# A change to a kernel

A Trainium2 kernel in Tile for eight cores. Each change is traced through the code before it is run; then its result is given, and at the end why.

## The inputs

From the reference program:

~~~python
kernel_name = 'mk_seq_preln_d1_jaxref_r4_ae2892'
~~~

The reference program's inputs, by name, type and shape, before any split over the cores:

~~~text
L0_attn_x: bfloat16 [16, 1024, 256]
L0_attn_W_omega: bfloat16 [256, 256]
L0_attn_b_omega: bfloat16 [256]
L0_attn_log_scale: bfloat16 [256]
L0_attn_ln_gamma: bfloat16 [1024]
L0_attn_ln_beta: bfloat16 [1024]
L0_attn_W1: bfloat16 [512, 1024]
L0_attn_b1: bfloat16 [512]
L0_attn_W2: bfloat16 [256, 512]
L0_attn_b2: bfloat16 [256]
L0_ffn_W1: bfloat16 [1024, 256]
L0_ffn_b1: bfloat16 [1024]
L0_ffn_W2: bfloat16 [256, 1024]
L0_ffn_b2: bfloat16 [256]
~~~

## The kernel

This version passes the check below.

~~~python
import numpy as np
import ml_dtypes
import concourse.bass as bass
import concourse.tile as tile
from concourse import mybir
from concourse.libnrt import (
    PhysicalAddress,
    get_dma_mask_from_physical,
    logical_to_physical_core_id,
)
BF = mybir.dt.bfloat16
F32 = mybir.dt.float32
I32 = mybir.dt.int32
I16 = mybir.dt.int16
ACT = mybir.ActivationFunctionType
ALU = mybir.AluOpType
PSUM = bass.MemoryType.PSUM
S = 1024
D = 256
EPS = 1e-5
TURN = 65536.0
SIN_SCALE = float(np.float32(2 * np.pi / TURN * (1 - 4e-7)))
CORES = 8
GROUPS = [
    (0, 0, 256),
    (0, 256, 384),
    (0, 640, 384),
    (1, 0, 384),
    (1, 384, 384),
    (1, 768, 256),
]
def input_shard_spec():
    every = ("core_a", "core_b", "hbm")
    return {
        "L0_attn_x": (every, None, None),
        "L0_attn_W1": (("core_a", "core_b"), None),
        "L0_attn_b1": (("core_a", "core_b"),),
        "L0_attn_W2": (every, None),
    }
def kernel(tc, ins, outs):
    nc = tc.nc
    out = outs[0]
    x = ins["L0_attn_x"]
    v, s, g, pe = nc.vector, nc.scalar, nc.gpsimd, nc.tensor
    pos = np.arange(1, S + 1, dtype=np.float64)
    ps = 1.0 / np.sqrt(pos)
    rows_np = np.stack([np.sqrt((pos - 1) / pos), ps]).astype(np.float32)
    tok = np.stack(
        [np.sqrt(pos) / 1024, ps / 1024, ps * ps / 1024, np.sqrt(pos), ps, ps], axis=-1
    )
    tok_np = tok.reshape(8, 128, 6).transpose(1, 0, 2).astype(np.float32).copy()
    rows_d = nc.inline_tensor(rows_np, name="rows_c")
    tok_d = nc.inline_tensor(tok_np, name="tok_c")
    id_d = nc.inline_tensor(np.eye(128, dtype=ml_dtypes.bfloat16), name="ident_c")
    from contextlib import ExitStack
    with ExitStack() as st:
        cp = st.enter_context(tc.tile_pool(name="consts", bufs=1))
        wn = st.enter_context(tc.tile_pool(name="wnat", bufs=1))
        sp = st.enter_context(tc.tile_pool(name="work", bufs=2))
        sm = st.enter_context(tc.tile_pool(name="small", bufs=3))
        po = st.enter_context(tc.tile_pool(name="outp", bufs=1))
        pmm = st.enter_context(tc.tile_pool(name="pmm", bufs=3, space=PSUM))
        ptr = st.enter_context(tc.tile_pool(name="ptr", bufs=1, space=PSUM))
        ptk = st.enter_context(tc.tile_pool(name="ptk", bufs=2, space=PSUM))
        pom = st.enter_context(tc.tile_pool(name="pom", bufs=2, space=PSUM))
        xt = {}
        def load_x(gi, eng):
            b, t0, n = GROUPS[gi]
            k = n // 128
            t = cp.tile([128, k, D], BF, name=f"x{gi}")
            eng.dma_start(
                out=t[:], in_=x[b, t0 : t0 + n, :].rearrange("(i p) d -> p i d", p=128)
            )
            xt[gi] = t
        pid = nc.sync.partition_id()
        load_x(0, nc.sync)
        wo_n = wn.tile([128, 2, 256], BF, name="wo_n")
        s.dma_start(
            out=wo_n[:], in_=ins["L0_attn_W_omega"].rearrange("(h p) d -> p h d", p=128)
        )
        def colvec(name, k, eng):
            t = wn.tile([128, k], BF, name=f"cv_{name}")
            eng.dma_start(out=t[:], in_=ins[name].rearrange("(k p) -> p k", p=128))
            return t
        ls_c = colvec("L0_attn_log_scale", 2, s)
        bo_c = colvec("L0_attn_b_omega", 2, s)
        ident = cp.tile([128, 128], BF, name="ident")
        nc.sync.dma_start(out=ident[:], in_=id_d[:, :])
        half = pid % 2
        w1_n = wn.tile([128, 2, 512], BF, name="w1_n")
        ga_r = wn.tile([128, 2, 512], BF, name="ga_r")
        be_r = wn.tile([128, 2, 512], BF, name="be_r")
        for q in range(2):
            ks = bass.ds((half if q == 0 else 1 - half) * 512, 512)
            nc.sync.dma_start(out=w1_n[:, q, :], in_=ins["L0_attn_W1"][:, ks])
            for t, nm in ((ga_r, "L0_attn_ln_gamma"), (be_r, "L0_attn_ln_beta")):
                nc.sync.dma_start(out=t[:, q, :], in_=ins[nm][ks].partition_broadcast(128))
        tokc = cp.tile([128, 8, 6], F32, name="tokc")
        nc.sync.dma_start(out=tokc[:], in_=tok_d[:, :, :])
        ratio = cp.tile([128, S], F32, name="ratio")
        btab = cp.tile([128, 2, S], F32, name="btab")
        nc.sync.dma_start(
            out=btab[:, 1, :256], in_=rows_d[1:2, :256].partition_broadcast(128)
        )
        f1_n = wn.tile([128, 2048], BF, name="f1_n")
        nc.sync.dma_start(
            out=f1_n[:].rearrange("p (m k) -> p m k", m=8),
            in_=ins["L0_ffn_W1"].rearrange("(p m) k -> p m k", p=128),
        )
        f2_n = wn.tile([128, 2048], BF, name="f2_n")
        nc.sync.dma_start(
            out=f2_n[:].rearrange("p (m k) -> p m k", m=2),
            in_=ins["L0_ffn_W2"].rearrange("(p m) k -> p m k", p=128),
        )
        b1_c = wn.tile([128, 1], BF, name="b1_c")
        s.dma_start(out=b1_c[:], in_=ins["L0_attn_b1"].rearrange("(p o) -> p o", o=1))
        w2_n = wn.tile([32, 512], BF, name="w2_n")
        s.dma_start(out=w2_n[:], in_=ins["L0_attn_W2"][:, :])
        f_n = wn.tile([128, 2, 256], BF, name="f_n")
        nc.sync.dma_start(
            out=f_n[:, 0, :], in_=ins["L0_ffn_W1"][bass.ds(pid * 128, 128), :]
        )
        nc.sync.dma_start(
            out=f_n[:, 1, :].rearrange("p (h k) -> p h k", h=2),
            in_=ins["L0_ffn_W2"].rearrange("(h p) k -> p h k", p=128)[
                :, :, bass.ds(pid * 128, 128)
            ],
        )
        nc.sync.dma_start(out=ratio[:, :256], in_=rows_d[0:1, :256].partition_broadcast(128))
        load_x(1, nc.sync)
        b2r = cp.tile([128, 256], BF, name="b2r")
        s.dma_start(out=b2r[:], in_=ins["L0_attn_b2"][:].partition_broadcast(128))
        nc.sync.dma_start(
            out=btab[:, 1, 256:], in_=rows_d[1:2, 256:].partition_broadcast(128)
        )
        nc.sync.dma_start(out=ratio[:, 256:], in_=rows_d[0:1, 256:].partition_broadcast(128))
        fb1_r = wn.tile([8, 128], BF, name="fb1_r")
        nc.sync.dma_start(out=fb1_r[:], in_=ins["L0_ffn_b1"].rearrange("(k p) -> k p", p=128))
        fb2r = cp.tile([128, 256], BF, name="fb2r")
        nc.sync.dma_start(out=fb2r[:], in_=ins["L0_ffn_b2"][:].partition_broadcast(128))
        for gi in range(2, len(GROUPS)):
            load_x(gi, nc.sync)
        ones_b = cp.tile([128, 1], BF, name="ones_b")
        v.memset(ones_b[:], 1.0)
        ones_f = cp.tile([128, 128], F32, name="ones_f")
        v.memset(ones_f[:], 1.0)
        halfpi = cp.tile([128, 1], F32, name="halfpi")
        v.memset(halfpi[:], float(np.pi / 2))
        mhalf = cp.tile([128, 8], F32, name="mhalf")
        v.memset(mhalf[:], -0.5)
        w = {}
        els = cp.tile([128, 2], F32, name="els")
        bvec = cp.tile([128, 2], F32, name="bvec")
        w1x = wn.tile([128, 1152], BF, name="w1x")
        g.memset(w1x[:, 1024:], 0.0)
        FW, F1O, F2O, W2O = 1280, 640, 896, 1152
        pay = cp.tile([128, FW], BF, name="pay")
        wcat = cp.tile([128, CORES, FW], BF, name="wcat")
        def transpose_blocks(dst_evac, blocks, width):
            t = pmm.tile([128, 1024], BF, name="tr", tag="mm")
            for off, n, src in blocks:
                pe.transpose(t[:, off : off + n], src, ident[:n, :n])
            dst_evac(t[:, :width])
        def prep_vec():
            s.activation(els[:], ls_c[:], ACT.Exp)
            v.tensor_scalar(
                out=els[:], in0=els[:], scalar1=float(TURN / (2 * np.pi)), scalar2=None,
                op0=ALU.mult,
            )
            v.tensor_tensor(out=bvec[:], in0=els[:], in1=bo_c[:], op=ALU.mult)
        def prep_btab(a, b):
            for h in range(2):
                g.tensor_scalar(
                    out=btab[:, h, a:b], in0=btab[:, 1, a:b], scalar1=bvec[:, h : h + 1],
                    scalar2=0.0, op0=ALU.mult, op1=ALU.add,
                )
        def prep_wo():
            wo_s = wn.tile([128, 2, 256], BF, name="wo_s")
            for h in range(2):
                v.tensor_scalar(
                    out=wo_s[:, h, :], in0=wo_n[:, h, :], scalar1=els[:, h : h + 1],
                    scalar2=None, op0=ALU.mult,
                )
            woT = cp.tile([128, 2, 256], BF, name="woT")
            transpose_blocks(
                lambda p: s.copy(out=woT[:].rearrange("p a b -> p (a b)"), in_=p),
                [
                    (kd * 256 + e * 128, 128, wo_s[:, e, kd * 128 : (kd + 1) * 128])
                    for kd in range(2)
                    for e in range(2)
                ],
                512,
            )
            w["woT"] = woT
        def prep_w1():
            sums = wn.tile([128, 4], F32, name="sums")
            junk = wn.tile([128, 1024], BF, name="junk1")
            flat = lambda t: t[:].rearrange("p q k -> p (q k)")
            v.scalar_tensor_tensor(
                out=w1x[:, :1024], in0=flat(w1_n), scalar=1.0, in1=flat(ga_r),
                op0=ALU.mult, op1=ALU.mult, accum_out=sums[:, 0:1],
            )
            v.scalar_tensor_tensor(
                out=junk[:], in0=flat(w1_n), scalar=1.0, in1=flat(be_r),
                op0=ALU.mult, op1=ALU.mult, accum_out=sums[:, 1:2],
            )
            v.tensor_scalar(
                out=sums[:, 2:3], in0=sums[:, 0:1], scalar1=1.0 / 1024, scalar2=None, op0=ALU.mult
            )
            v.tensor_scalar(
                out=w1x[:, :512], in0=w1x[:, :512], scalar1=sums[:, 2:3], scalar2=None,
                op0=ALU.subtract,
            )
            v.tensor_tensor(out=sums[:, 3:4], in0=sums[:, 1:2], in1=b1_c[:], op=ALU.add)
            v.tensor_copy(out=w1x[:, 1024:1025], in_=sums[:, 3:4])
            v.tensor_tensor(
                out=w1x[:, 1025:1026], in0=sums[:, 3:4], in1=w1x[:, 1024:1025], op=ALU.subtract
            )
        def prep_w1_tr():
            transpose_blocks(
                lambda p: s.copy(out=pay[:, :F1O], in_=p),
                [
                    (j * 128, 128, w1x[:, k * 128 : (k + 1) * 128])
                    for j, k in enumerate((0, 1, 2, 3, 8))
                ],
                F1O,
            )
        asum = wn.tile([128, 2], F32, name="asum")
        fq = wn.tile([128, 2, 256], BF, name="fq")
        def prep_abs1():
            ajunk = wn.tile([128, 2048], BF, name="ajunk")
            s.activation(ajunk[:], f1_n[:], ACT.Abs, accum_out=asum[:, 0:1])
        def prep_abs2():
            v.tensor_reduce(
                out=asum[:, 1:2], in_=f2_n[:], axis=mybir.AxisListType.X, op=ALU.add,
                apply_absolute_value=True,
            )
        def prep_quant():
            aps = ptr.tile([128, 4], F32, name="aps", tag="tr")
            pe.matmul(aps[:, 0:2], ones_f[:], asum[:], start=True, stop=True)
            th = wn.tile([128, 4], F32, name="th")
            c = 0.5 / float(1024 * 256)
            for q, sg in enumerate((1.0, -1.0)):
                v.tensor_scalar(
                    out=th[:, 2 * q : 2 * q + 2], in0=aps[:, 0:2], scalar1=sg * c,
                    scalar2=sg * 0.5 * EPS, op0=ALU.mult, op1=ALU.add,
                )
            lo = wn.tile([128, 2, 256], BF, name="qlo")
            hi = wn.tile([128, 2, 256], BF, name="qhi")
            for q in range(2):
                v.tensor_scalar(
                    out=hi[:, q, :], in0=f_n[:, q, :], scalar1=th[:, q : q + 1], scalar2=None,
                    op0=ALU.is_gt,
                )
                v.tensor_scalar(
                    out=lo[:, q, :], in0=f_n[:, q, :], scalar1=th[:, 2 + q : 3 + q],
                    scalar2=None, op0=ALU.is_lt,
                )
            v.tensor_tensor(out=fq[:], in0=hi[:], in1=lo[:], op=ALU.subtract)
        def prep_f_tr():
            transpose_blocks(
                lambda p: s.copy(out=pay[:, F1O:], in_=p),
                [(q * 128, 128, fq[:, q // 2, (q % 2) * 128 :][:, :128]) for q in range(4)]
                + [(512 + k * 32, 32, w2_n[:, k * 128 : (k + 1) * 128]) for k in range(4)],
                FW - F1O,
            )
        def gather_weights():
            inc = cc.remote_dma_broadcast_einops(
                wcat[:], pay[:], remote_sem=cc.sems[NG], repeat="R p f -> S p R f"
            )
            cc.wait_inc(cc.sems[NG], inc, acquire=[wcat[:]])
        def prep_bias():
            cps = ptr.tile([128, 16], F32, name="cps", tag="tr")
            for m in range(4):
                pe.matmul(
                    cps[:, m : m + 1], wcat[:, 2 * m, 512:F1O], ones_b[:],
                    start=True, stop=True,
                )
            c1 = cp.tile([128, 4], F32, name="c1")
            v.tensor_copy(out=c1[:], in_=cps[:, :4])
            w["c1"] = c1
        def prep_fb1():
            t = pmm.tile([128, 1024], BF, name="tr", tag="mm")
            pe.transpose(t[:, :8], fb1_r[:], ident[:8, :8])
            fb1 = cp.tile([128, 8], F32, name="fb1")
            v.tensor_copy(out=fb1[:], in_=t[:, :8])
            w["fb1"] = fb1
        G = {gi: {} for gi in range(len(GROUPS))}
        NG = len(GROUPS)
        LAST = NG - 1
        def dims(gi):
            b, t0, N = GROUPS[gi]
            return t0, N, N // 128, t0 // 128
        def a_ln(gi):
            t0, N, k, i0 = dims(gi)
            xg = xt[gi]
            bst = sm.tile([128, 4, 6], F32, name="bst", tag="bst")
            mv = sm.tile([128, 4, 2], F32, name="mv", tag="mv")
            for i in range(k):
                v.bn_stats(out=bst[:, i, :], in_=xg[:, i, :])
            for i in range(k):
                v.bn_aggr(out=mv[:, i, :], in_=bst[:, i, :])
            sc = sm.tile([128, 8, 4], F32, name="sc", tag="sc")
            ve, rstd, rp, nmean, r1, nb2, v1, t1 = (sc[:, j, :k] for j in range(8))
            mean, var = mv[:, :k, 0], mv[:, :k, 1]
            g.tensor_scalar(out=ve, in0=var, scalar1=1.0, scalar2=EPS, op0=ALU.mult, op1=ALU.add)
            g.tensor_tensor(out=rstd, in0=ve, in1=mhalf[:, :k], op=ALU.pow)
            v.tensor_scalar(out=nmean, in0=mean, scalar1=-1.0, scalar2=None, op0=ALU.mult)
            G[gi].update(r1=r1, nb2=nb2, v1=v1, t1=t1, rstd=rstd, rp=rp, nmean=nmean, var=var)
        def a_xp(gi):
            t0, N, k, i0 = dims(gi)
            xg, q = xt[gi], G[gi]
            e = v if gi == 0 else g
            e.tensor_tensor(out=q["rp"], in0=q["rstd"], in1=tokc[:, i0 : i0 + k, 4], op=ALU.mult)
            xp = sp.tile([128, 4, D], BF, name="xp", tag="xp", bufs=2)
            for i in range(k):
                e.tensor_scalar(
                    out=xp[:, i, :], in0=xg[:, i, :], scalar1=q["nmean"][:, i : i + 1],
                    scalar2=q["rp"][:, i : i + 1], op0=ALU.add, op1=ALU.mult,
                )
            q["xp"] = xp
            r1, nb2, v1, t1, rstd, nmean, var = (
                q[n] for n in ("r1", "nb2", "v1", "t1", "rstd", "nmean", "var")
            )
            g.tensor_scalar(out=r1, in0=rstd, scalar1=1.0, scalar2=1.0, op0=ALU.mult, op1=ALU.add)
            g.tensor_tensor(out=nb2, in0=nmean, in1=rstd, op=ALU.mult)
            g.tensor_tensor(out=t1, in0=rstd, in1=rstd, op=ALU.mult)
            g.tensor_tensor(out=t1, in0=t1, in1=var, op=ALU.mult)
            g.tensor_scalar(out=v1, in0=t1, scalar1=0.25, scalar2=EPS, op0=ALU.mult, op1=ALU.add)
        def a_xres(gi):
            t0, N, k, i0 = dims(gi)
            xg, q = xt[gi], G[gi]
            xres = sp.tile([128, 4, D], BF, name="xres", tag="xres", bufs=3)
            for i in range(k):
                g.tensor_scalar(
                    out=xres[:, i, :], in0=xg[:, i, :], scalar1=q["r1"][:, i : i + 1],
                    scalar2=q["nb2"][:, i : i + 1], op0=ALU.mult, op1=ALU.add,
                )
                g.tensor_tensor(out=xres[:, i, :], in0=xres[:, i, :], in1=b2r[:], op=ALU.add)
            q["xres"] = xres
        def a_tr(gi):
            t0, N, k, i0 = dims(gi)
            xp = G[gi]["xp"]
            xpT = sp.tile([128, 2, 512], BF, name="xpT", tag="xpT")
            tp = ptr.tile([128, 2, 512], BF, name="tp", tag="tr")
            for i in range(k):
                for h in range(2):
                    pe.transpose(
                        tp[:, h, i * 128 : (i + 1) * 128], xp[:, i, h * 128 : (h + 1) * 128], ident[:]
                    )
            s.copy(out=xpT[:, :, :N], in_=tp[:, :, :N])
            G[gi]["xpT"] = xpT
        def a_om(gi, h):
            t0, N, k, i0 = dims(gi)
            xpT = G[gi]["xpT"]
            if h == 0:
                G[gi]["phi"] = sp.tile([128, 2, 512], I32, name="phi", tag="phi")
            phi = G[gi]["phi"]
            if True:
                om = pom.tile([128, 512], F32, name="om", tag="om")
                for kd in range(2):
                    pe.matmul(
                        om[:, :N], w["woT"][:, kd, h * 128 : (h + 1) * 128], xpT[:, kd, :N],
                        start=kd == 0, stop=kd == 1,
                    )
                init = 0.0
                if t0:
                    pN = GROUPS[gi - 1][2]
                    init = G[gi - 1]["phi"][:, h, pN - 1 : pN]
                v.tensor_tensor_scan(
                    phi[:, h, :N], btab[:, h, t0 : t0 + N], om[:, :N], init, ALU.add, ALU.add
                )
        def a_sin(gi):
            t0, N, k, i0 = dims(gi)
            phi = G[gi]["phi"]
            low = phi[:].bitcast(I16).rearrange("p h (n two) -> p h n two", two=2)[:, :, :N, 0]
            cs = sp.tile([128, 2, 2, 512], BF, name="cs", tag="cs")
            ab = sp.tile([128, 2, 512], F32, name="ab", tag="ab", bufs=1)
            s.activation(ab[:, :, :N], low, ACT.Abs)
            s.activation(cs[:, 0, :, :N], ab[:, :, :N], ACT.Sin, scale=-SIN_SCALE, bias=halfpi[:])
            s.activation(cs[:, 1, :, :N], low, ACT.Sin, scale=SIN_SCALE)
            G[gi]["cs"] = cs
        def a_cm(gi):
            t0, N, k, i0 = dims(gi)
            cs, xpT = G[gi]["cs"], G[gi]["xpT"]
            cm = sp.tile([128, 2, 2, 512], BF, name="cm", tag="cm")
            for j in range(2):
                v.tensor_tensor(
                    out=cm[:, j, :, :N], in0=cs[:, j, :, :N], in1=xpT[:, :, :N], op=ALU.mult
                )
            G[gi]["cm"] = cm
            G[gi]["Y"] = sp.tile([128, 2, 2, 512], BF, name="Y", tag="Y")
            G[gi]["Y2"] = sp.tile([128, 2, 2, 512], BF, name="Y2", tag="Y2", bufs=1)
        def a_y(gi, j):
            t0, N, k, i0 = dims(gi)
            cm, Y = G[gi]["cm"], G[gi]["Y"]
            for h in range(2):
                init = 0.0
                if t0:
                    pN = GROUPS[gi - 1][2]
                    init = G[gi - 1]["Y"][:, j, h, pN - 1 : pN]
                v.tensor_tensor_scan(
                    Y[:, j, h, :N], ratio[:, t0 : t0 + N], cm[:, j, h, :N], init, ALU.mult, ALU.add
                )
        def a_y2(gi, j):
            t0, N, k, i0 = dims(gi)
            s.activation(G[gi]["Y2"][:, j, :, :N], G[gi]["Y"][:, j, :, :N], ACT.Square)
        def a_ret(gi):
            t0, N, k, i0 = dims(gi)
            Y, cs = G[gi]["Y"], G[gi]["cs"]
            m1 = sp.tile([128, 2, 2, 512], BF, name="m1", tag="m1", bufs=1)
            m2 = sp.tile([128, 2, 2, 512], BF, name="m2", tag="m2", bufs=1)
            R = sp.tile([128, 2, 2, 512], BF, name="R", tag="R")
            f = lambda t: t.rearrange("p a b n -> p (a b) n")
            v.tensor_tensor(
                out=f(m1[:])[:, :, :N], in0=f(Y[:])[:, :, :N], in1=f(cs[:])[:, :, :N], op=ALU.mult
            )
            v.tensor_tensor(out=R[:, 0, :, :N], in0=m1[:, 0, :, :N], in1=m1[:, 1, :, :N], op=ALU.add)
            for j in range(2):
                v.tensor_tensor(
                    out=m2[:, j, :, :N], in0=Y[:, 1 - j, :, :N], in1=cs[:, j, :, :N], op=ALU.mult
                )
            v.tensor_tensor(out=R[:, 1, :, :N], in0=m2[:, 0, :, :N], in1=m2[:, 1, :, :N], op=ALU.subtract)
            G[gi]["R"] = R
        def a_stat(gi):
            t0, N, k, i0 = dims(gi)
            q = G[gi]
            cm, R, Y2 = q["cm"], q["R"], q["Y2"]
            ss = ptr.tile([128, 4, 4], F32, name="ss", tag="tr")
            for c, src in ((0, cm), (2, Y2), (1, R)):
                for i in range(k):
                    sl = slice(i * 128, (i + 1) * 128)
                    for u in range(4):
                        pe.matmul(
                            ss[:, i, c : c + 1], src[:, u // 2, u % 2, sl], ones_b[:],
                            start=u == 0, stop=u == 3,
                        )
            sb = sm.tile([128, 4, 8], F32, name="sb", tag="sb")
            v.tensor_tensor(out=sb[:, :k, 0:3], in0=ss[:, :k, 0:3], in1=tokc[:, i0 : i0 + k, 0:3], op=ALU.mult)
            v.tensor_tensor(out=sb[:, :k, 3], in0=sb[:, :k, 0], in1=sb[:, :k, 1], op=ALU.add)
            v.tensor_tensor(out=sb[:, :k, 5], in0=sb[:, :k, 2], in1=q["v1"], op=ALU.add)
            v.tensor_tensor(out=sb[:, :k, 4], in0=sb[:, :k, 3], in1=sb[:, :k, 3], op=ALU.mult)
            v.tensor_tensor(out=sb[:, :k, 5], in0=sb[:, :k, 5], in1=sb[:, :k, 4], op=ALU.subtract)
            g.tensor_tensor(out=sb[:, :k, 6], in0=sb[:, :k, 5], in1=mhalf[:, :k], op=ALU.pow)
            AB = sm.tile([128, 4, 2], BF, name="AB", tag="AB")
            for j in range(2):
                g.tensor_tensor(
                    out=AB[:, :k, j], in0=sb[:, :k, 6], in1=tokc[:, i0 : i0 + k, 3 + j], op=ALU.mult
                )
            q["AB"] = AB
        def a_rows(gi):
            t0, N, k, i0 = dims(gi)
            AB = G[gi]["AB"]
            rows = sp.tile([128, 2, 512], BF, name="rows", tag="rows", bufs=1)
            for j in range(2):
                rp_ = pmm.tile([128, 512], F32, name="rowp", tag="mm")
                for i in range(k):
                    pe.matmul(
                        rp_[:, i * 128 : (i + 1) * 128],
                        AB[:, i, j : j + 1].to_broadcast([128, 128]), ident[:],
                        start=True, stop=True,
                    )
                s.copy(out=rows[:, j, :N], in_=rp_[:, :N])
            G[gi]["rows"] = rows
        def a_cx(gi):
            t0, N, k, i0 = dims(gi)
            q = G[gi]
            rows = q["rows"]
            cx = sp.tile([128, 8, 512], BF, name="cx", tag="cx", bufs=2)
            for j, src in enumerate((q["cm"], q["R"])):
                v.tensor_tensor(
                    out=cx[:, 4 * j : 4 * j + 4, :N],
                    in0=src[:].rearrange("p a b n -> p (a b) n")[:, :, :N],
                    in1=rows[:, j : j + 1, :N].to_broadcast([128, 4, N]), op=ALU.mult,
                )
            q["cx"] = cx
        def m_w1(gi, m):
            t0, N, k, i0 = dims(gi)
            cx = G[gi]["cx"]
            if m == 0:
                G[gi]["h1"] = sp.tile([128, 4, 512], BF, name="h1", tag="h1", bufs=1)
            h1 = G[gi]["h1"]
            z = pmm.tile([128, 512], F32, name="z", tag="mm")
            for kk in range(8):
                pe.matmul(
                    z[:, :N], wcat[:, 2 * m + kk // 4, (kk % 4) * 128 :][:, :128], cx[:, kk, :N],
                    start=kk == 0, stop=kk == 7,
                )
            s.activation(h1[:, m, :N], z[:, :N], ACT.Gelu, bias=w["c1"][:, m : m + 1])
        def m_w2(gi):
            t0, N, k, i0 = dims(gi)
            q = G[gi]
            h1, xres = q["h1"], q["xres"]
            x1 = sp.tile([128, 4, D], BF, name="x1", tag="x1")
            bst = sm.tile([128, 4, 6], F32, name="bst2", tag="bst2")
            mv = sm.tile([128, 4, 2], F32, name="mv2", tag="mv2")
            for p in range((k + 1) // 2):
                e = min(2 * p + 2, k)
                z = ptk.tile([128, 2, 256], F32, name="zt", tag="tk")
                for i in range(2 * p, e):
                    u = i - 2 * p
                    for kk in range(4):
                        pe.matmul(
                            z[:, u, :], h1[:, kk, i * 128 : (i + 1) * 128], wcat[:, :, W2O + kk * 32 : W2O + (kk + 1) * 32],
                            start=kk == 0, stop=kk == 3,
                        )
                v.tensor_tensor(
                    out=x1[:, 2 * p : e, :], in0=z[:, : e - 2 * p, :], in1=xres[:, 2 * p : e, :],
                    op=ALU.add,
                )
            for i in range(k):
                v.bn_stats(out=bst[:, i, :], in_=x1[:, i, :])
            for i in range(k):
                v.bn_aggr(out=mv[:, i, :], in_=bst[:, i, :])
            sc = sm.tile([128, 3, 4], F32, name="sc2", tag="sc2")
            ve, rstd, nmean = (sc[:, j, :k] for j in range(3))
            g.tensor_scalar(out=ve, in0=mv[:, :k, 1], scalar1=1.0, scalar2=EPS, op0=ALU.mult, op1=ALU.add)
            g.tensor_tensor(out=rstd, in0=ve, in1=mhalf[:, :k], op=ALU.pow)
            v.tensor_scalar(out=nmean, in0=mv[:, :k, 0], scalar1=-1.0, scalar2=None, op0=ALU.mult)
            q.update(x1=x1, rstd2=rstd, nmean2=nmean)
        def m_xn(gi):
            t0, N, k, i0 = dims(gi)
            q = G[gi]
            xn = sp.tile([128, 4, D], BF, name="xn", tag="xn", bufs=1)
            for i in range(k):
                g.tensor_scalar(
                    out=xn[:, i, :], in0=q["x1"][:, i, :], scalar1=q["nmean2"][:, i : i + 1],
                    scalar2=q["rstd2"][:, i : i + 1], op0=ALU.add, op1=ALU.mult,
                )
            q["xn"] = xn
        def m_x1b(gi):
            t0, N, k, i0 = dims(gi)
            q = G[gi]
            x1b = sp.tile([128, 4, D], BF, name="x1b", tag="x1b")
            for i in range(k):
                g.tensor_tensor(out=x1b[:, i, :], in0=q["x1"][:, i, :], in1=fb2r[:], op=ALU.add)
            q["x1b"] = x1b
        def m_tr(gi):
            t0, N, k, i0 = dims(gi)
            xn = G[gi]["xn"]
            xnT = sp.tile([128, 2, 512], BF, name="xnT", tag="xnT")
            tp = ptr.tile([128, 2, 512], BF, name="tp2", tag="tr")
            for i in range(k):
                for h in range(2):
                    pe.transpose(
                        tp[:, h, i * 128 : (i + 1) * 128], xn[:, i, h * 128 : (h + 1) * 128], ident[:]
                    )
            s.copy(out=xnT[:, :, :N], in_=tp[:, :, :N])
            G[gi]["xnT"] = xnT
        def m_f1(gi, part):
            t0, N, k, i0 = dims(gi)
            xnT = G[gi]["xnT"]
            if "hf" not in G[gi]:
                G[gi]["hf"] = sp.tile([128, 8, 512], BF, name="hf", tag="hf", bufs=1)
                G[gi]["o"] = po.tile([128, k, D], BF, name=f"o{gi}")
            hf = G[gi]["hf"]
            for m in part:
                z = pmm.tile([128, 512], F32, name="zf", tag="mm")
                for kd in range(2):
                    pe.matmul(
                        z[:, :N], wcat[:, m, F1O + kd * 128 : F1O + (kd + 1) * 128], xnT[:, kd, :N],
                        start=kd == 0, stop=kd == 1,
                    )
                s.activation(hf[:, m, :N], z[:, :N], ACT.Relu, bias=w["fb1"][:, m : m + 1])
        def m_f2(gi, part):
            t0, N, k, i0 = dims(gi)
            q = G[gi]
            hf, o, x1b = q["hf"], q["o"], q["x1b"]
            a, b = part * k // 2, (part + 1) * k // 2
            z = ptk.tile([128, 2, 256], F32, name="zo", tag="tk")
            for i in range(a, b):
                for kk in range(8):
                    pe.matmul(
                        z[:, i - a, :], hf[:, kk, i * 128 : (i + 1) * 128], wcat[:, kk, F2O:W2O],
                        start=kk == 0, stop=kk == 7,
                    )
            v.tensor_tensor(out=o[:, a:b, :], in0=z[:, : b - a, :], in1=x1b[:, a:b, :], op=ALU.add)
        recv = [
            nc.dram_tensor(f"rv{gi}", [CORES - 1, n, D], BF)
            for gi, (_, _, n) in enumerate(GROUPS)
        ]
        with tc.collective(
            replica_groups=[list(range(CORES))],
            shared_outs=[wcat[:]] + [r[:, :, :] for r in recv],
            sems=len(GROUPS) + 1,
        ) as cc, tc.manual_schedule():
            def arms():
                for arm in tc.SwitchCoreId([mybir.EngineType.Pool], n=512):
                    lg = arm.logical
                    base = lg - lg % CORES
                    node = arm.node_id_4 & 1
                    root = logical_to_physical_core_id(base, node, trn_type="TRN2")
                    yield arm, base, lg % CORES, node, root
            def send(gi):
                o = G[gi]["o"]
                b, t0, N = GROUPS[gi]
                nc.sync.dma_start(
                    out=out[b, t0 : t0 + N, :].rearrange("(i p) d -> p i d", p=128), in_=o[:]
                )
                for arm, base, r, node, root in arms():
                    if r:
                        pa = PhysicalAddress.from_phys(root, node_id=arm.node_id_4)
                        cc.remote_dma(
                            recv[gi][r - 1].rearrange("(i p) d -> p i d", p=128), o[:], remote_sem=cc.sems[gi],
                            pid=pa.pnc, routing_id=pa.rid,
                            dma_engine_mask=get_dma_mask_from_physical(arm.pa.phys, root),
                        )
            def collect(gi):
                b, t0, N = GROUPS[gi]
                for arm, base, r, node, root in arms():
                    if r == 0:
                        total = 0
                        for q in range(1, CORES):
                            src = logical_to_physical_core_id(base + q, node, trn_type="TRN2")
                            total += bin(get_dma_mask_from_physical(src, root)).count("1")
                        cc.wait_entry_barrier(synchronizes=[recv[gi][:, :, :]])
                        cc.wait_inc(cc.sems[gi], total, acquire=[recv[gi][:, :, :]])
                with tc.If(pid == 0):
                    nc.sync.dma_start(
                        out=out[2 + b :: 2, t0 : t0 + N, :].rearrange("q n d -> q (n d)"),
                        in_=recv[gi][:, :, :].rearrange("q n d -> q (n d)"),
                    )
            def has(i):
                return 0 <= i < NG
            def period(i):
                F, M = has(i), has(i - 1)
                P1, P2, P3 = (has(i + j) for j in (1, 2, 3))
                if P1:
                    a_cm(i + 1)
                    a_y(i + 1, 0)
                if F:
                    m_w1(i, 0)
                if M:
                    m_tr(i - 1)
                if P1:
                    a_y(i + 1, 1)
                if F:
                    m_w1(i, 1)
                if P2:
                    a_tr(i + 2)
                if P1:
                    a_xres(i + 1)
                    a_ret(i + 1)
                if M:
                    m_f1(i - 1, (0, 1))
                if F:
                    m_w1(i, 2)
                if P2:
                    a_om(i + 2, 0)
                    a_om(i + 2, 1)
                if M:
                    m_f1(i - 1, (2, 3))
                if F:
                    m_w1(i, 3)
                if P1:
                    a_y2(i + 1, 0)
                    a_y2(i + 1, 1)
                if P3:
                    a_ln(i + 3)
                    a_xp(i + 3)
                if M:
                    m_f1(i - 1, (4, 5))
                if P1:
                    a_stat(i + 1)
                if M:
                    m_f1(i - 1, (6, 7))
                if P2:
                    a_sin(i + 2)
                if F:
                    m_w2(i)
                if P1:
                    a_rows(i + 1)
                if M:
                    m_f2(i - 1, 0)
                if F:
                    m_xn(i)
                if P1:
                    a_cx(i + 1)
                if F:
                    m_x1b(i)
                if M:
                    m_f2(i - 1, 1)
                if M:
                    send(i - 1)
                if has(i - 2):
                    collect(i - 2)
            prep_vec()
            prep_wo()
            a_ln(0)
            prep_btab(0, 256)
            a_xp(0)
            a_tr(0)
            prep_w1()
            a_om(0, 0)
            a_om(0, 1)
            prep_abs1()
            prep_w1_tr()
            a_sin(0)
            prep_abs2()
            prep_quant()
            prep_f_tr()
            gather_weights()
            a_ln(1)
            a_xp(1)
            prep_btab(256, S)
            prep_fb1()
            a_cm(0)
            a_y(0, 0)
            a_tr(1)
            a_y(0, 1)
            a_y2(0, 0)
            a_y2(0, 1)
            a_ret(0)
            a_om(1, 0)
            a_om(1, 1)
            a_ln(2)
            a_stat(0)
            a_sin(1)
            a_rows(0)
            a_cx(0)
            a_xres(0)
            a_xp(2)
            prep_bias()
            for i in range(NG + 1):
                period(i)
            collect(NG - 1)
~~~

## The check

Each version is built for the chip and then run in the instruction-level simulator with its race detector on. The run must end, and the outputs must be finite and agree with the reference within bounds. A version can fail by a data race, a semaphore race, a deadlock, NaN or inf, wrong values, a read of memory that it has not written, or a refusal by the build. The simulator fills memory that was never written with NaN and refuses most reads of bytes that still belong to an earlier tile. Tile gives a tile its slot at its first write; tiles of one tag take their slots in the order in which the code first writes them, while other ready work may be reordered; a deadlock over slots is found when the kernel is built. The race detector takes semaphore waits and drains, with what follows from them, as order. Queue order serves between TensorE's matmuls and transposes, except in the row-tile case below; on another engine it does not order a compute instruction's write after an earlier compute instruction's read, whatever the distance. It also counts as data races, when nothing orders them, two engines on one PSUM bank and 32-partition quadrant, reads included; two matmuls from different row tiles of one tiling mode into one bank and quadrant; and two Pool instructions in which different Q7 cores both read or both write the same 16 partitions, the cores being counted from each operand's start partition. A wait on an engine's compute instruction covers its earlier compute instructions. Most reads of SBUF or PSUM bytes last written under another tensor's name are refused, padding included.

## Change 1, to the kernel above

~~~diff
--- before.py
+++ after.py
@@ -35,6 +35,7 @@
         "L0_attn_x": (every, None, None),
         "L0_attn_W1": (("core_a", "core_b"), None),
         "L0_attn_b1": (("core_a", "core_b"),),
+        "L0_attn_ln_beta": ("hbm",),
         "L0_attn_W2": (every, None),
     }
 def kernel(tc, ins, outs):
@@ -86,36 +87,10 @@
         bo_c = colvec("L0_attn_b_omega", 2, s)
         ident = cp.tile([128, 128], BF, name="ident")
         nc.sync.dma_start(out=ident[:], in_=id_d[:, :])
-        half = pid % 2
-        w1_n = wn.tile([128, 2, 512], BF, name="w1_n")
-        ga_r = wn.tile([128, 2, 512], BF, name="ga_r")
-        be_r = wn.tile([128, 2, 512], BF, name="be_r")
-        for q in range(2):
-            ks = bass.ds((half if q == 0 else 1 - half) * 512, 512)
-            nc.sync.dma_start(out=w1_n[:, q, :], in_=ins["L0_attn_W1"][:, ks])
-            for t, nm in ((ga_r, "L0_attn_ln_gamma"), (be_r, "L0_attn_ln_beta")):
-                nc.sync.dma_start(out=t[:, q, :], in_=ins[nm][ks].partition_broadcast(128))
-        tokc = cp.tile([128, 8, 6], F32, name="tokc")
-        nc.sync.dma_start(out=tokc[:], in_=tok_d[:, :, :])
         ratio = cp.tile([128, S], F32, name="ratio")
         btab = cp.tile([128, 2, S], F32, name="btab")
-        nc.sync.dma_start(
-            out=btab[:, 1, :256], in_=rows_d[1:2, :256].partition_broadcast(128)
-        )
-        f1_n = wn.tile([128, 2048], BF, name="f1_n")
-        nc.sync.dma_start(
-            out=f1_n[:].rearrange("p (m k) -> p m k", m=8),
-            in_=ins["L0_ffn_W1"].rearrange("(p m) k -> p m k", p=128),
-        )
-        f2_n = wn.tile([128, 2048], BF, name="f2_n")
-        nc.sync.dma_start(
-            out=f2_n[:].rearrange("p (m k) -> p m k", m=2),
-            in_=ins["L0_ffn_W2"].rearrange("(p m) k -> p m k", p=128),
-        )
-        b1_c = wn.tile([128, 1], BF, name="b1_c")
-        s.dma_start(out=b1_c[:], in_=ins["L0_attn_b1"].rearrange("(p o) -> p o", o=1))
-        w2_n = wn.tile([32, 512], BF, name="w2_n")
-        s.dma_start(out=w2_n[:], in_=ins["L0_attn_W2"][:, :])
+        tokc = cp.tile([128, 8, 6], F32, name="tokc")
+        vrow = wn.tile([20, 128], BF, name="vrow")
         f_n = wn.tile([128, 2, 256], BF, name="f_n")
         nc.sync.dma_start(
             out=f_n[:, 0, :], in_=ins["L0_ffn_W1"][bass.ds(pid * 128, 128), :]
@@ -126,19 +101,43 @@
                 :, :, bass.ds(pid * 128, 128)
             ],
         )
+        nc.sync.dma_start(out=tokc[:], in_=tok_d[:, :, :])
+        load_x(1, nc.sync)
+        nc.sync.dma_start(
+            out=btab[:, 1, :256], in_=rows_d[1:2, :256].partition_broadcast(128)
+        )
+        half = pid % 2
+        w1_n = wn.tile([128, 2, 512], BF, name="w1_n")
+        for q in range(2):
+            hq = half if q == 0 else 1 - half
+            nc.sync.dma_start(
+                out=w1_n[:, q, :], in_=ins["L0_attn_W1"][:, bass.ds(hq * 512, 512)]
+            )
+            nc.sync.dma_start(
+                out=vrow[4 * q : 4 * q + 4, :],
+                in_=ins["L0_attn_ln_gamma"].rearrange("(k p) -> k p", p=128)[bass.ds(hq * 4, 4), :],
+            )
+        g.dma_start(
+            out=vrow[8:12, :], in_=ins["L0_attn_ln_beta"].rearrange("(k p) -> k p", p=128)
+        )
+        g.dma_start(
+            out=vrow[12:20, :], in_=ins["L0_ffn_b1"].rearrange("(k p) -> k p", p=128)
+        )
+        b1_c = wn.tile([128, 1], BF, name="b1_c")
+        g.dma_start(out=b1_c[:], in_=ins["L0_attn_b1"].rearrange("(p o) -> p o", o=1))
+        w2_n = wn.tile([32, 512], BF, name="w2_n")
+        nc.sync.dma_start(out=w2_n[:], in_=ins["L0_attn_W2"][:, :])
         nc.sync.dma_start(out=ratio[:, :256], in_=rows_d[0:1, :256].partition_broadcast(128))
-        load_x(1, nc.sync)
-        b2r = cp.tile([128, 256], BF, name="b2r")
-        s.dma_start(out=b2r[:], in_=ins["L0_attn_b2"][:].partition_broadcast(128))
         nc.sync.dma_start(
             out=btab[:, 1, 256:], in_=rows_d[1:2, 256:].partition_broadcast(128)
         )
         nc.sync.dma_start(out=ratio[:, 256:], in_=rows_d[0:1, 256:].partition_broadcast(128))
-        fb1_r = wn.tile([8, 128], BF, name="fb1_r")
-        nc.sync.dma_start(out=fb1_r[:], in_=ins["L0_ffn_b1"].rearrange("(k p) -> k p", p=128))
+        load_x(2, nc.sync)
+        b2r = cp.tile([128, 256], BF, name="b2r")
+        nc.sync.dma_start(out=b2r[:], in_=ins["L0_attn_b2"][:].partition_broadcast(128))
         fb2r = cp.tile([128, 256], BF, name="fb2r")
         nc.sync.dma_start(out=fb2r[:], in_=ins["L0_ffn_b2"][:].partition_broadcast(128))
-        for gi in range(2, len(GROUPS)):
+        for gi in range(3, len(GROUPS)):
             load_x(gi, nc.sync)
         ones_b = cp.tile([128, 1], BF, name="ones_b")
         v.memset(ones_b[:], 1.0)
@@ -151,9 +150,7 @@
         w = {}
         els = cp.tile([128, 2], F32, name="els")
         bvec = cp.tile([128, 2], F32, name="bvec")
-        w1x = wn.tile([128, 1152], BF, name="w1x")
-        g.memset(w1x[:, 1024:], 0.0)
-        FW, F1O, F2O, W2O = 1280, 640, 896, 1152
+        FW, F1O, F2O, W2O = 1156, 516, 772, 1028
         pay = cp.tile([128, FW], BF, name="pay")
         wcat = cp.tile([128, CORES, FW], BF, name="wcat")
         def transpose_blocks(dst_evac, blocks, width):
@@ -161,7 +158,10 @@
             for off, n, src in blocks:
                 pe.transpose(t[:, off : off + n], src, ident[:n, :n])
             dst_evac(t[:, :width])
+        g.memset(pay[:, 514:516], 0.0)
+        dummy = wn.tile([128, 2], F32, name="dummy")
         def prep_vec():
+            s.activation(dummy[:, 0:1], halfpi[:], ACT.Exp)
             s.activation(els[:], ls_c[:], ACT.Exp)
             v.tensor_scalar(
                 out=els[:], in0=els[:], scalar1=float(TURN / (2 * np.pi)), scalar2=None,
@@ -192,52 +192,80 @@
                 512,
             )
             w["woT"] = woT
+        vec = cp.tile([128, 20], F32, name="vec")
+        vecb = cp.tile([128, 20], BF, name="vecb")
+        w1T = wn.tile([128, 1024], BF, name="w1T")
+        ps1 = {}
+        def prep_w1_tr():
+            t = pmm.tile([128, 1024], BF, name="tr", tag="mm")
+            pe.transpose(t[:, :20], vrow[:], ident[:20, :20])
+            v.tensor_copy(out=vec[:], in_=t[:, :20])
+            v.tensor_copy(out=vecb[:], in_=t[:, :20])
+            transpose_blocks(
+                lambda p: s.copy(out=w1T[:], in_=p),
+                [
+                    (k * 128, 128, w1_n[:, k // 4, (k % 4) * 128 :][:, :128])
+                    for k in range(8)
+                ],
+                1024,
+            )
+        def prep_w1_mean():
+            gm = wn.tile([128, 8], BF, name="gm")
+            v.tensor_scalar(
+                out=gm[:], in0=vec[:, 0:8], scalar1=1.0 / 1024, scalar2=None, op0=ALU.mult
+            )
+            t = pmm.tile([128, 512], F32, name="mps", tag="mm")
+            for k in range(8):
+                pe.matmul(
+                    t[:, :128], gm[:, k : k + 1].to_broadcast([128, 128]),
+                    w1T[:, k * 128 : (k + 1) * 128], start=k == 0, stop=k == 7,
+                )
+            u = ptr.tile([128, 16], F32, name="cps", tag="tr")
+            for k in range(4):
+                pe.matmul(
+                    u[:, 0:1], w1T[:, k * 128 : (k + 1) * 128], vecb[:, 8 + k : 9 + k],
+                    start=k == 0, stop=k == 3,
+                )
+            ps1["mean"], ps1["c"] = t, u
         def prep_w1():
-            sums = wn.tile([128, 4], F32, name="sums")
-            junk = wn.tile([128, 1024], BF, name="junk1")
-            flat = lambda t: t[:].rearrange("p q k -> p (q k)")
+            for k in range(4):
+                v.scalar_tensor_tensor(
+                    out=pay[:, k * 128 : (k + 1) * 128], in0=w1T[:, k * 128 : (k + 1) * 128],
+                    scalar=vec[:, k : k + 1], in1=ps1["mean"][:, :128],
+                    op0=ALU.mult, op1=ALU.subtract,
+                )
+            c = wn.tile([128, 1], F32, name="chalf")
             v.scalar_tensor_tensor(
-                out=w1x[:, :1024], in0=flat(w1_n), scalar=1.0, in1=flat(ga_r),
-                op0=ALU.mult, op1=ALU.mult, accum_out=sums[:, 0:1],
-            )
-            v.scalar_tensor_tensor(
-                out=junk[:], in0=flat(w1_n), scalar=1.0, in1=flat(be_r),
-                op0=ALU.mult, op1=ALU.mult, accum_out=sums[:, 1:2],
-            )
-            v.tensor_scalar(
-                out=sums[:, 2:3], in0=sums[:, 0:1], scalar1=1.0 / 1024, scalar2=None, op0=ALU.mult
-            )
-            v.tensor_scalar(
-                out=w1x[:, :512], in0=w1x[:, :512], scalar1=sums[:, 2:3], scalar2=None,
-                op0=ALU.subtract,
-            )
-            v.tensor_tensor(out=sums[:, 3:4], in0=sums[:, 1:2], in1=b1_c[:], op=ALU.add)
-            v.tensor_copy(out=w1x[:, 1024:1025], in_=sums[:, 3:4])
+                out=c[:], in0=b1_c[:], scalar=0.5, in1=ps1["c"][:, 0:1],
+                op0=ALU.mult, op1=ALU.add,
+            )
+            v.tensor_copy(out=pay[:, 512:513], in_=c[:])
             v.tensor_tensor(
-                out=w1x[:, 1025:1026], in0=sums[:, 3:4], in1=w1x[:, 1024:1025], op=ALU.subtract
-            )
-        def prep_w1_tr():
-            transpose_blocks(
-                lambda p: s.copy(out=pay[:, :F1O], in_=p),
-                [
-                    (j * 128, 128, w1x[:, k * 128 : (k + 1) * 128])
-                    for j, k in enumerate((0, 1, 2, 3, 8))
-                ],
-                F1O,
+                out=pay[:, 513:514], in0=c[:], in1=pay[:, 512:513], op=ALU.subtract
             )
         asum = wn.tile([128, 2], F32, name="asum")
+        part = wn.tile([1, 2], F32, name="part")
+        parts = wn.tile([1, CORES, 2], F32, name="parts")
         fq = wn.tile([128, 2, 256], BF, name="fq")
-        def prep_abs1():
-            ajunk = wn.tile([128, 2048], BF, name="ajunk")
-            s.activation(ajunk[:], f1_n[:], ACT.Abs, accum_out=asum[:, 0:1])
-        def prep_abs2():
-            v.tensor_reduce(
-                out=asum[:, 1:2], in_=f2_n[:], axis=mybir.AxisListType.X, op=ALU.add,
-                apply_absolute_value=True,
-            )
+        def prep_abs():
+            for q in range(2):
+                v.tensor_reduce(
+                    out=asum[:, q : q + 1], in_=f_n[:, q, :], axis=mybir.AxisListType.X,
+                    op=ALU.add, apply_absolute_value=True,
+                )
+            t = ptr.tile([128, 16], F32, name="aps", tag="tr")
+            pe.matmul(t[0:1, 0:2], ones_f[:, 0:1], asum[:], start=True, stop=True)
+            v.tensor_copy(out=part[:], in_=t[0:1, 0:2])
+            inc = cc.remote_dma_broadcast_einops(
+                parts[:], part[:], remote_sem=cc.sems[NG + 1], repeat="R p f -> S p R f"
+            )
+            cc.wait_inc(cc.sems[NG + 1], inc, acquire=[parts[:]])
         def prep_quant():
-            aps = ptr.tile([128, 4], F32, name="aps", tag="tr")
-            pe.matmul(aps[:, 0:2], ones_f[:], asum[:], start=True, stop=True)
+            aps = ptr.tile([128, 16], F32, name="aps2", tag="tr")
+            for c in range(CORES):
+                pe.matmul(
+                    aps[:, 0:2], ones_f[0:1, :], parts[:, c, :], start=c == 0, stop=c == CORES - 1
+                )
             th = wn.tile([128, 4], F32, name="th")
             c = 0.5 / float(1024 * 256)
             for q, sg in enumerate((1.0, -1.0)):
@@ -270,21 +298,16 @@
             )
             cc.wait_inc(cc.sems[NG], inc, acquire=[wcat[:]])
         def prep_bias():
-            cps = ptr.tile([128, 16], F32, name="cps", tag="tr")
-            for m in range(4):
-                pe.matmul(
-                    cps[:, m : m + 1], wcat[:, 2 * m, 512:F1O], ones_b[:],
-                    start=True, stop=True,
+            ca = wn.tile([128, 2, 4], F32, name="ca")
+            cv = wcat[:].rearrange("p (m two) f -> p two m f", two=2)
+            for q in range(2):
+                v.tensor_tensor(
+                    out=ca[:, q, :], in0=cv[:, q, :, 512], in1=cv[:, q, :, 513], op=ALU.add
                 )
             c1 = cp.tile([128, 4], F32, name="c1")
-            v.tensor_copy(out=c1[:], in_=cps[:, :4])
+            v.tensor_tensor(out=c1[:], in0=ca[:, 0, :], in1=ca[:, 1, :], op=ALU.add)
             w["c1"] = c1
-        def prep_fb1():
-            t = pmm.tile([128, 1024], BF, name="tr", tag="mm")
-            pe.transpose(t[:, :8], fb1_r[:], ident[:8, :8])
-            fb1 = cp.tile([128, 8], F32, name="fb1")
-            v.tensor_copy(out=fb1[:], in_=t[:, :8])
-            w["fb1"] = fb1
+            w["fb1"] = vec[:, 12:20]
         G = {gi: {} for gi in range(len(GROUPS))}
         NG = len(GROUPS)
         LAST = NG - 1
@@ -581,8 +604,8 @@
         ]
         with tc.collective(
             replica_groups=[list(range(CORES))],
-            shared_outs=[wcat[:]] + [r[:, :, :] for r in recv],
-            sems=len(GROUPS) + 1,
+            shared_outs=[wcat[:], parts[:]] + [r[:, :, :] for r in recv],
+            sems=len(GROUPS) + 2,
         ) as cc, tc.manual_schedule():
             def arms():
                 for arm in tc.SwitchCoreId([mybir.EngineType.Pool], n=512):
@@ -622,17 +645,17 @@
                     )
             def has(i):
                 return 0 <= i < NG
-            def period(i):
+            def period(i, skip=()):
                 F, M = has(i), has(i - 1)
                 P1, P2, P3 = (has(i + j) for j in (1, 2, 3))
-                if P1:
+                if P1 and not skip:
                     a_cm(i + 1)
                     a_y(i + 1, 0)
                 if F:
                     m_w1(i, 0)
                 if M:
                     m_tr(i - 1)
-                if P1:
+                if P1 and not skip:
                     a_y(i + 1, 1)
                 if F:
                     m_w1(i, 1)
@@ -657,11 +680,12 @@
                     a_y2(i + 1, 1)
                 if P3:
                     a_ln(i + 3)
-                    a_xp(i + 3)
                 if M:
                     m_f1(i - 1, (4, 5))
                 if P1:
                     a_stat(i + 1)
+                if P3:
+                    a_xp(i + 3)
                 if M:
                     m_f1(i - 1, (6, 7))
                 if P2:
@@ -684,43 +708,47 @@
                     send(i - 1)
                 if has(i - 2):
                     collect(i - 2)
+            a_ln(0)
             prep_vec()
             prep_wo()
-            a_ln(0)
             prep_btab(0, 256)
+            s.activation(dummy[:, 1:2], halfpi[:], ACT.Sin)
             a_xp(0)
             a_tr(0)
-            prep_w1()
+            prep_abs()
+            a_ln(1)
+            a_xp(1)
             a_om(0, 0)
             a_om(0, 1)
-            prep_abs1()
             prep_w1_tr()
+            prep_w1_mean()
+            a_tr(1)
+            prep_btab(256, S)
             a_sin(0)
-            prep_abs2()
+            prep_w1()
             prep_quant()
             prep_f_tr()
             gather_weights()
-            a_ln(1)
-            a_xp(1)
-            prep_btab(256, S)
-            prep_fb1()
+            a_om(1, 0)
+            a_om(1, 1)
+            a_sin(1)
             a_cm(0)
             a_y(0, 0)
-            a_tr(1)
             a_y(0, 1)
             a_y2(0, 0)
             a_y2(0, 1)
             a_ret(0)
-            a_om(1, 0)
-            a_om(1, 1)
             a_ln(2)
             a_stat(0)
-            a_sin(1)
+            a_cm(1)
+            a_y(1, 0)
             a_rows(0)
             a_cx(0)
             a_xres(0)
             a_xp(2)
+            a_y(1, 1)
             prep_bias()
-            for i in range(NG + 1):
+            period(0, skip=("cm",))
+            for i in range(1, NG + 1):
                 period(i)
             collect(NG - 1)
~~~

### Trace

1. The diff in order.
 - Spec: `L0_attn_ln_beta` is sharded on `hbm`.
 - Loads: `ga_r`, `be_r`, `f1_n`, `f2_n` and `fb1_r` go. `vrow` [20,128] collects gamma, beta and ffn_b1, and several loads move or change queue.
 - Layout: `FW, F1O, F2O, W2O = 1156, 516, 772, 1028`. `w1x` goes, and `pay[:, 514:516]` is zeroed.
 - `dummy` activations are added.
 - W1 preparation is now `prep_w1_tr`, `prep_w1_mean`, `prep_w1`, with tags "mm" and "tr".
 - `prep_abs` sums the core's own shard and broadcasts `part` into `parts` on semaphore NG+1. `prep_quant` sums `parts`.
 - `prep_bias` adds columns 512 and 513 on Vector, and `fb1` becomes `vec[:, 12:20]`.
 - The collective gains `parts[:]` and one semaphore.
 - `period` gains `skip` and moves `a_xp`. The prologue is reordered.

2. Who writes `vrow`? For q=0 and q=1, rows 0–3 and 4–7 take gamma rows `bass.ds(hq * 4, 4)`, own half first. Rows 8–11 take beta, which now has 512 values, so "(k p)" gives exactly 4 rows. Rows 12–19 take 8 rows of ffn_b1. All 20 rows are written before the transpose, which fills `t[:, :20]`. The count is even, so the paired 2-byte writes the Trainium skill describes for PE transposes land whole. `vec` and `vecb` read only those 20 columns.

3. Does the beta shard match the W1 columns used with it? `half = pid % 2` selects the own half. `m_w1` reads `wcat[:, 2 * m + kk // 4]`, so core 2m holds features 0–511 and core 2m+1 holds 512–1023. The `hbm` index is therefore the low bit of pid, and the beta shard pairs with `w1T` blocks 0–3, which are q=0. They match.

4. The W1 arithmetic. Block k of `w1T` is W1 transposed, features on partitions and rows r on columns. The mean group runs k=0 (start) to k=7 (stop), and every output partition gets the sum of gamma·W1/1024 at column r. `gm` is a bf16 gamma scaled by a power of two, so nothing is lost. For k=0 to 3, `pay` = w1T·gamma − mean, which is the old centred weight without its first rounding. Each instruction has one PSUM tensor, and `vec` is an fp32 pointer scalar.

5. The bias. `u[:, 0:1]` accumulates four blocks against `vecb[:, 8..11]`, with rows r on partitions. `c` = 0.5·b1 + half the beta sum, split into high and low in columns 512 and 513. `prep_bias` adds both columns over both cores 2m and 2m+1, giving b1 once and the whole beta sum. The index `cv[:, q, :, 512]` gives [128,4], and the partition is row r, as the Gelu bias needs. Closed.

6. The payload. 4·128=512, plus two bias columns, plus two zeros, gives 516. Then 256 to 772, 256 to 1028, 128 to 1156. `prep_f_tr` evacuates 640 columns, and 1156−516=640. The memset covers 514 and 515, so all 1156 columns are written before the broadcast.

7. The quantiser sum. `f_n[:,0]` is 128×256 of W1 and `f_n[:,1]` is 2×128 rows by 128 columns of W2. Eight cores cover each 1024×256 weight once, so the divisor holds. `t[0:1, 0:2]` is written by a matmul with a one-column stationary operand, and exactly that is copied to `part`. `parts[:, c, :]` for c=0 to 7 is accumulated with K=1 in one row tile, start at c=0 and stop at c=7. `ones_f[0:1, :]` and `parts` both start at partition 0.

8. Can the new broadcast meet the other's increments? It uses `cc.sems[NG + 1]` = 7, and `len(GROUPS) + 2` = 8 gives indices 0 to 7. `gather_weights` keeps 6 and sends keep 0 to 5. `cc.wait_inc(..., acquire=[parts[:]])` stands before the first read. `parts` is in `shared_outs`, and neither it nor `part` is rewritten. All cores send before they wait. A one-partition payload is new for this call, and no printed line forbids it.

9. The "tr" slot, `bufs=1`. First writes now run: tp(0), aps, cps (`u`), tp(1), aps2, ss(0). `u` is written in `prep_w1_mean` but read in `prep_w1`, which stands after `a_tr(1)`. Does tp(1) waiting for `u` close a cycle? The transposes of tp(1) wait for Vector's `c` instruction. That needs `b1_c`, the `u` matmuls (earlier on TensorE) and, ahead of it on Vector, four multiplies needing `w1T`, `vec` and the mean tile. The `w1T` copy precedes the xpT(1) copy on ScalarE. Vector's earlier work includes the `vec` copies, `gm` and the scans of `a_om(0)`; none of it needs tp(1). The chain is TensorE `u` → Vector `prep_w1` → TensorE tp(1) → ScalarE copy, without a loop. It would stop only if the builder held all engines to one global order, which no printed line states.

10. The "mm" tag, three slots. prep_wo's tile, vrow's transpose, the w1T transpose and the mean come in order. The fourth reuses prep_wo's slot, freed by its `s.copy`. The mean stays live until `prep_w1`, with no further "mm" request before it except `prep_f_tr`, which follows.

11. The reordered prologue. `a_om(1)` needs `btab` 256 to 639, written by `prep_btab(256, S)` beforehand, and phi(0), also earlier. `a_cm(1)` takes the second cm slot; cm(0) is read by `a_cx(0)` later and cm(2) comes only in period 1. Y2(1) is first written in period 0, after `a_stat(0)` reads Y2(0). xpT(2) in period 0 reuses xpT(0), last read by `a_cm(0)`. `period(0, skip=("cm",))` omits only the `a_cm(1)` and `a_y(1, ·)` done earlier; `a_ret(1)` still runs there.

12. `a_xp(i+3)` now follows `a_stat(i+1)`. `a_stat(i+1)` needs v1 of group i+1, set by `a_xp` two periods earlier or in the prologue. sc has three slots: group 3 takes group 0's after `a_stat(0)` and `a_xres(0)`. Nothing breaks.

13. Smaller operands. `dummy` reads the set `halfpi` and is never read. `fb1` as a slice of `vec` indexes [128,1] as before. The removed 4 KiB tiles outweigh the additions in SBUF, and PSUM stays at 3+1+2+2 = 8 banks.

14. Weighing. Values, padding, semaphores and slots close on printed lines. The riskiest new access is tp(1) behind `u` in the single "tr" slot. It is closed by `in1=ps1["c"][:, 0:1]` in `prep_w1`, which depends on nothing from `a_tr(1)`. The next is the one-partition broadcast, ordered by its own `wait_inc`. The forecast is a pass, with a slot deadlock as the main remaining risk.

Verdict before the run: it passes the check (chance of passing: 70 in 100).

### Result

The version passed the check.

## Why change 1 passed

A near version read memory that it had not written, or went out of bounds:

~~~text
concourse.bass_interp.WorkerFailure: Worker process crashed during simulation: 1 (exit code 1), 2 (exit code 1), 3 (exit code 1), 4 (exit code 1), 5 (exit code 1), 6 (exit code 1), 7 (exit code 1), 8 (exit code 1)
Worker 1 raised RuntimeError: Attempt to read data for sbuf tensor pay_180 (id: 32) accessed memory that's partially uninitialized
(The other workers' errors are in this exception's `raised`, and on stderr.)
~~~

From that version to this one:

~~~diff
--- before.py
+++ after.py
@@ -159,4 +159,5 @@
                 pe.transpose(t[:, off : off + n], src, ident[:n, :n])
             dst_evac(t[:, :width])
+        g.memset(pay[:, 514:516], 0.0)
         dummy = wn.tile([128, 2], F32, name="dummy")
         def prep_vec():
~~~

The easiest place to break was the payload's padding. With `FW, F1O, F2O, W2O = 1156, 516, 772, 1028`, `prep_w1` writes `pay` columns 0–511, then 512 and 513, and `prep_f_tr` writes from `F1O`, 516 to 1155. Only `g.memset(pay[:, 514:516], 0.0)` writes columns 514 and 515, while `gather_weights` pushes all of `pay[:]`.

The near version lacks exactly that line. Its message names `pay_180` as "partially uninitialized", and the message does not name the instruction; in the printed code only the broadcast reads columns 514 and 515, since the other read of `pay`, in `prep_w1`, takes column 512 alone. The rule comes from the check: most reads of unwritten bytes are refused, even where the values do not matter. `prep_bias` reads only columns 512 and 513, so the padding never reaches an output.

In the kernel before the change, `s.copy(out=pay[:, :F1O], in_=p)` filled columns 0–639 from transposed `w1x` blocks, and `g.memset(w1x[:, 1024:], 0.0)` had filled the unused part of the last block. The change removed both, and `prep_w1`'s writes, the two-column memset and the earlier start of `prep_f_tr` at 516 take their place.

The new partial sums also hold. `cc.wait_inc(cc.sems[NG + 1], inc, acquire=[parts[:]])` stands before the `parts` reads in `prep_quant` and makes them wait for the count, on a semaphore no other transfer uses.

The trace in hindsight. The forecast was right. Step 6 decided it: it added up every column range of `pay` to 1156 and named the memset of 514 and 515 as what completes the payload, though step 14 ranked the "tr" slot and the small broadcast as riskier. 

Step 3 took the `hbm` index to be the low bit of `pid` without a printed line that defines it; the passing values agree with it. Step 8's doubt about a one-partition broadcast and step 9's about a slot cycle are settled for the build and the simulator. A chip run of either is not run.

To carry over. When a repacked broadcast buffer is filled by separate writers instead of one full-width copy, add up the columns each writes against everything the broadcast reads, alignment padding included.
